# A change to a kernel

A Trainium2 kernel in raw Bass. Each change is traced through the code before it is run; then its result is given, and at the end why.

## The reference

~~~python
import numpy as np
import jax
import jax.numpy as jnp
def _softmax(x, axis=-1):
    return jax.nn.softmax(x, axis=axis)
def _gelu(x):
    return jax.nn.gelu(x, approximate=True)
def _silu(x):
    return jax.nn.silu(x)
def _sigmoid(x):
    return jax.nn.sigmoid(x)
def _layernorm(x, axis=-1, eps=1e-05):
    m = jnp.mean(x, axis=axis, keepdims=True)
    v = jnp.var(x, axis=axis, keepdims=True)
    return (x - m) / jnp.sqrt(v + eps)
def _scatter_add(tgt, idx, src, axis=0):
    return tgt.at[idx].add(src)
def _segment_sum(src, seg, n):
    return jax.ops.segment_sum(src, seg, n)
kernel_name = 'mk_gnn_preln_d2_gnn_r8_32da44'
def setup_inputs(seed: int=0):
    np.random.seed(seed)
    _w = jnp.asarray
    def _rec_inputs():
        import jax
        import jax.numpy as jnp
        _gk = jax.random.key(seed)
        x = -0.000202 + 1 * jax.random.normal(jax.random.fold_in(_gk, 1), (6250, 64), jnp.float32)
        src = jax.random.randint(jax.random.fold_in(_gk, 2), (200000,), 0, 6250, jnp.int32)
        dst = jax.random.randint(jax.random.fold_in(_gk, 3), (200000,), 0, 6250, jnp.int32)
        _o = jnp.argsort(dst, stable=True)
        src = src[_o]
        dst = dst[_o]
        edge_attr_64 = -8.16379e-05 + 0.999858 * jax.random.normal(jax.random.fold_in(_gk, 12), (200000, 64), jnp.float32)
        return (x, src, dst, edge_attr_64)
    x, src, dst, edge_attr_64 = _rec_inputs()
    def _L0_gnn_setup():
        import jax, jax.numpy as jnp
        import numpy as np
        N_NODES = 12500
        N_EDGES = 150000
        D = 64
        key = jax.random.key(seed)
        k1, k2, k3 = jax.random.split(key, 3)
        x = jax.random.normal(k1, (N_NODES, D), dtype=jnp.float32)
        edge_index = jax.random.randint(k2, (2, N_EDGES), 0, N_NODES, dtype=jnp.int64)
        W = jax.random.normal(k3, (D, D), dtype=jnp.float32) / np.sqrt(D)
        b = jnp.zeros((D,), dtype=jnp.float32)
        return {'x': x, 'edge_index': edge_index, 'W': W, 'b': b}
    _L0_gnn_all = _L0_gnn_setup()
    _L0_gnn_in = {k: v for k, v in _L0_gnn_all.items() if k in ('W', 'b')}
    del _L0_gnn_all
    def _L1_gnn_setup():
        import jax, jax.numpy as jnp
        import numpy as np
        N_NODES = 12500
        N_EDGES = 200000
        D = 64
        def _mlp(x, W1, b1, W2, b2):
            return jnp.dot(jax.nn.relu(jnp.dot(x, W1) + b1), W2) + b2
        key = jax.random.key(seed)
        ks = jax.random.split(key, 12)
        s = lambda fan_in: 1.0 / np.sqrt(fan_in)
        return {'node_x': jax.random.normal(ks[0], (N_NODES, D), jnp.float32), 'edge_x': jax.random.normal(ks[1], (N_EDGES, D), jnp.float32), 'sources': jax.random.randint(ks[2], (N_EDGES,), 0, N_NODES), 'targets': jax.random.randint(ks[3], (N_EDGES,), 0, N_NODES), 'msg_W1': jax.random.normal(ks[4], (3 * D, D), jnp.float32) * s(3 * D), 'msg_b1': jnp.zeros((D,), jnp.float32), 'msg_W2': jax.random.normal(ks[5], (D, D), jnp.float32) * s(D), 'msg_b2': jnp.zeros((D,), jnp.float32), 'upd_W1': jax.random.normal(ks[6], (2 * D, D), jnp.float32) * s(2 * D), 'upd_b1': jnp.zeros((D,), jnp.float32), 'upd_W2': jax.random.normal(ks[7], (D, D), jnp.float32) * s(D), 'upd_b2': jnp.zeros((D,), jnp.float32)}
    _L1_gnn_all = _L1_gnn_setup()
    _L1_gnn_in = {k: v for k, v in _L1_gnn_all.items() if k in ('msg_W1', 'msg_b1', 'msg_W2', 'msg_b2', 'upd_W1', 'upd_b1', 'upd_W2', 'upd_b2')}
    del _L1_gnn_all
    return {'x': x, 'src': src, 'dst': dst, 'edge_attr_64': edge_attr_64, 'L0_gnn_W': _L0_gnn_in['W'], 'L0_gnn_b': _L0_gnn_in['b'], 'L1_gnn_msg_W1': _L1_gnn_in['msg_W1'], 'L1_gnn_msg_b1': _L1_gnn_in['msg_b1'], 'L1_gnn_msg_W2': _L1_gnn_in['msg_W2'], 'L1_gnn_msg_b2': _L1_gnn_in['msg_b2'], 'L1_gnn_upd_W1': _L1_gnn_in['upd_W1'], 'L1_gnn_upd_b1': _L1_gnn_in['upd_b1'], 'L1_gnn_upd_W2': _L1_gnn_in['upd_W2'], 'L1_gnn_upd_b2': _L1_gnn_in['upd_b2']}
def reference(x, src, dst, edge_attr_64, L0_gnn_W, L0_gnn_b, L1_gnn_msg_W1, L1_gnn_msg_b1, L1_gnn_msg_W2, L1_gnn_msg_b2, L1_gnn_upd_W1, L1_gnn_upd_b1, L1_gnn_upd_W2, L1_gnn_upd_b2):
    import jax
    import jax.numpy as jnp
    def _L0_gnn_ref(x, edge_index, W, b):
        import jax, jax.numpy as jnp
        import numpy as np
        N_NODES = 12500
        N_EDGES = 150000
        D = 64
        n = x.shape[0]
        row, col = (edge_index[0], edge_index[1])
        ones = jnp.ones((edge_index.shape[1],), dtype=x.dtype)
        deg = jax.ops.segment_sum(ones, col, num_segments=n) + 1.0
        dis = jax.lax.rsqrt(deg)
        h = x @ W
        norm = dis[row] * dis[col]
        msg = h[row] * norm[:, None]
        agg = jax.ops.segment_sum(msg, col, num_segments=n)
        agg = agg + h * (dis * dis)[:, None]
        out = agg + b
        return x + jax.nn.gelu(out, approximate=False)
    def _L1_gnn_ref(node_x, edge_x, sources, targets, msg_W1, msg_b1, msg_W2, msg_b2, upd_W1, upd_b1, upd_W2, upd_b2):
        import jax, jax.numpy as jnp
        import numpy as np
        N_NODES = 12500
        N_EDGES = 200000
        D = 64
        def _mlp(x, W1, b1, W2, b2):
            return jnp.dot(jax.nn.relu(jnp.dot(x, W1) + b1), W2) + b2
        num_nodes = node_x.shape[0]
        source_x = jnp.take(node_x, sources, axis=0)
        target_x = jnp.take(node_x, targets, axis=0)
        message_in = jnp.concatenate((source_x, target_x, edge_x), axis=1)
        message_x = _mlp(message_in, msg_W1, msg_b1, msg_W2, msg_b2)
        agg = jax.ops.segment_sum(message_x, targets, num_segments=num_nodes)
        update_in = jnp.concatenate((agg, node_x), axis=1)
        return _mlp(update_in, upd_W1, upd_b1, upd_W2, upd_b2)
    edge_index = jnp.stack([src, dst])
    h = jnp.maximum(_layernorm(x, axis=-1), 0.0)
    x = x + _L0_gnn_ref(h, edge_index, L0_gnn_W, L0_gnn_b)
    h = jnp.maximum(_layernorm(x, axis=-1), 0.0)
    x = x + _L1_gnn_ref(h, edge_attr_64, src, dst, L1_gnn_msg_W1, L1_gnn_msg_b1, L1_gnn_msg_W2, L1_gnn_msg_b2, L1_gnn_upd_W1, L1_gnn_upd_b1, L1_gnn_upd_W2, L1_gnn_upd_b2)
    return x
_drawn_inputs = setup_inputs
def setup_inputs(seed=0):
    import zlib
    import numpy as np
    out = dict(_drawn_inputs(seed))
    spreads = {'L0_gnn_b': (0.0, 0.522),
     'L1_gnn_msg_b1': (0.0, 0.1),
     'L1_gnn_msg_b2': (0.0, 0.1),
     'L1_gnn_upd_b1': (0.0, 0.8),
     'L1_gnn_upd_b2': (0.0, 0.606)}
    factors = {}
    for name, (base, spread) in spreads.items():
        noise = np.random.default_rng([zlib.crc32(name.encode()), seed]).standard_normal(out[name].shape)
        drawn = base * np.exp(spread * noise) if base else spread * noise
        out[name] = jnp.asarray(drawn.astype(out[name].dtype))
    for name, factor in factors.items():
        out[name] = (out[name] * factor).astype(out[name].dtype)
    return out
~~~

## The kernel

This version passes the check below. Parts that the changes do not touch are left out, as marked.

~~~python
import concourse.bass as bass
from concourse import mybir
from concourse.alu_op_type import AluOpType as ALU
from contextlib import ExitStack
def gnn_two_layers(nc: bass.Bass, x, src, dst, edge_x, l0_w, l0_b, msg_w1, msg_b1, msg_w2, msg_b2,
                   upd_w1, upd_b1, upd_w2, upd_b2, out):
    f32, i32, bf16, fp16 = mybir.dt.float32, mybir.dt.int32, mybir.dt.bfloat16, mybir.dt.float16
    ACT = mybir.ActivationFunctionType
    AX = mybir.AxisListType.X
    N, D = x.shape
    E = src.shape[0]
    P = 128
    NB = 50
    NP = NB * P
    NFULL, NREST = N // P, N % P
    T = 8
    SB = T * P
    NSB = -(-E // SB)
# ... lines 19 to 21 left out
    CH = -(-E // (P * P))
    COLS = CH * P
    W = 64
    PASSES = -(-N // W)
# ... lines 26 to 45 stand in the diff
    ROW_BANK = (2, 5)
    assert NB % 2 == 0
# ... lines 48 to 82 left out
    def wide(ap, axis, n):
        shape = list(ap.shape)
        shape[axis] = n
        return ap.broadcast_to(shape)
    ctx = ExitStack()
    with ctx:
        def sb(name, shape, dt=f32):
            return ctx.enter_context(nc.sbuf_tensor(name, shape, dt))
# ... lines 91 to 95 left out
        iota_bw = sb("iota_bw", [P, BW])
        iota_w = iota_bw[:, 0:W]
        digit = sb("digit", [P, P, T], bf16)
# ... lines 99 to 123 left out
        base_fast = sb("base_fast", [P, NSB])
        base = sb("base", [P, NSB])
        base_i = sb("base_i", [1, NSB], i32)
        base_pass = sb("base_pass", [P, NSB])
        bad = sb("bad", [P, 1])
        general = sb("general", [P, 1])
# ... lines 130 to 140 left out
        X = sb("X", [P, NB, D])
        H = sb("H", [P, NB + 1, D])
        Y = sb("Y", [P, NB, D])
        Z = sb("Z", [P, NB, D])
        hT = sb("hT", [P, NB * P])
# ... lines 146 to 159 left out
        work = sb("work", [P, (HS + 1) * NPART * D // 2])
        gtab = work[:, :].bitcast(bf16).rearrange("p (h k d) -> p h k d", k=NPART, d=D)
        eo = work[:, 0:U * T * 2 * D].rearrange("p (u t d) -> p u t d", u=U, t=T)
        wb = sb("wb", [P, U, D])
        eoT = sb("eoT", [P, 2, T, P])
# ... lines 165 to 173 stand in the diff
        node_cmp = sb("node_cmp", [P, BLK])
        slot_cmp0 = sb("slot_cmp0", [P, CHUNKS])
# ... lines 176 to 179 left out
        key_of = raw[:, :, :].rearrange("p c e -> p (c e)")[:, 0:NSB * T].bitcast(f32)
        raw_flat = rawf[:, :, :].rearrange("p c e -> p (c e)")
        src_lo_i = raw_flat[:, 0:NSB * T].bitcast(i32)
        src_lo = raw_flat[:, 0:NSB * T // 2].bitcast(bf16)
        expand = rows[:, :, :, :].rearrange("p u t d -> p (u t d)")[:, 0:T * P].rearrange("p (q m) -> p q m", m=P)
        slot_i = sb("slot_i", [P, 1], i32)
# ... lines 186 to 201 stand in the diff
        o = NPT * BINS // 2
        bin_oh = acc[:, 0:o].bitcast(bf16).rearrange("p (q b t) -> p q b t", b=BINS, t=RT)
# ... lines 204 to 226 left out
        psum = ctx.enter_context(nc.psum_tensor("psum", [P, 8, 512], f32))
        s_const = sem("s_const")
# ... lines 229 to 292 left out
        counted = sem("counted")
# ... lines 294 to 296 left out
        placed = sem("placed")
# ... lines 298 to 389 left out
        def _(sp):
# ... lines 391 to 464 left out
            def load_window(s, k):
                b0 = sp.value_load(base_i[0:1, bass.ds(s, 1)], min_val=0, max_val=NP - W)
# ... lines 467 to 487 left out
            sp.wait_ge(s_bd, 16 * NCHUNK)
# ... lines 489 to 518 left out
            sp.wait_ge(s_gd, 16 * NCHUNK)
        @block.gpsimd
        def _(pool):
            nc.gpsimd.memset(ones[:, :], 1.0).then_inc(s_const, 1)
            nc.gpsimd.iota(iota_bw[:, :], [[1, BW]], base=0, channel_multiplier=0,
                           allow_small_or_imprecise_dtypes=True).then_inc(s_const, 1)
            nc.gpsimd.iota(digit[:, :, :], [[1, P], [0, T]], base=0, channel_multiplier=0,
                           allow_small_or_imprecise_dtypes=True).then_inc(s_const, 1)
            nc.gpsimd.memset(zeros[:, :], 0.0).then_inc(s_const, 1)
            nc.gpsimd.memset(ones_b[:, :], 1.0)
            pool.wait_ge(s_const, 1)
            nc.gpsimd.affine_select(out=ident[:, :], in_=ones[:, :], compare_op=ALU.is_equal, fill=0.0, base=0,
                                    pattern=[[-1, P]], channel_multiplier=1).then_inc(s_const, 1)
            nc.gpsimd.affine_select(out=first_row[:, :], in_=ones[:, :], compare_op=ALU.is_equal, fill=0.0, base=0,
                                    pattern=[[0, P]], channel_multiplier=1).then_inc(s_const, 1)
            nc.gpsimd.memset(base_pass[:, :], 0.0).then_inc(s_const, 1)
            nc.gpsimd.memset(eps_t[:, :], LN_EPS).then_inc(s_const, 1)
# ... lines 536 to 547 stand in the diff
            steps = [0]
            def link(ins):
                steps[0] += 1
                ins.then_inc(s_pool, 1)
                pool.wait_ge(s_pool, steps[0])
            link(nc.gpsimd.memset(ones_w[:, :], 1.0))
            link(nc.gpsimd.affine_select(out=before_me[:, :], in_=ones_w[:, :], compare_op=ALU.is_gt, fill=0.0, base=0,
                                         pattern=[[1, P]], channel_multiplier=-1))
            link(nc.gpsimd.affine_select(out=before_me[:, :], in_=before_me[:, :], compare_op=ALU.not_equal, fill=MARK, base=0,
                                         pattern=[[1, P]], channel_multiplier=-1))
# ... lines 558 to 564 left out
            G = nc.gpsimd
# ... lines 566 to 614 left out
            pool.wait_ge(s_gd, 16 * NCHUNK)
# ... lines 616 to 622 left out
            pool.wait_ge(counted, NCB * BT + BT)
# ... lines 624 to 626 left out
            G.tensor_tensor(chunk_src, chunk_src, wide(pe_src.rearrange("p (n c) -> p n c", c=1), 2, CHUNKS),
                            ALU.mult).then_inc(s_chunksrc, 1)
# ... lines 629 to 635 left out
            pool.wait_ge(s_ad[1], 16 * (NCHUNK - C_USED))
            gather_passes(1, passes1, range(U), added, a_dram)
        @block.vector
        def _(dve):
            chain = [0]
            def link(ins):
                chain[0] += 1
                ins.then_inc(s_v, 1)
                dve.wait_ge(s_v, chain[0])
            V = nc.vector
# ... lines 646 to 652 stand in the diff
            for c in range(0, CH, 4):
                m = min(4, CH - c)
                dve.wait_ge(s_tabT, c // 4 + 1)
                link(V.tensor_copy(dstf[:, c * P:(c + m) * P], psum[:, c // 4, 0:m * P]))
            V.memset(s1[:, :], 0.0).then_inc(s_dst_ready, 1)
# ... lines 658 to 667 stand in the diff
                link(V.scalar_tensor_tensor(bad[:, :], general[:, :], limit, bad[:, :], ALU.is_ge, ALU.add))
                link(V.tensor_reduce(general[:, :], ap[:, 0:whole], AX, ALU.min))
                link(V.scalar_tensor_tensor(bad[:, :], general[:, :], 0.0, bad[:, :], ALU.is_lt, ALU.add))
                if rest:
                    link(V.scalar_tensor_tensor(bad[0:rest, :], ap[0:rest, whole:whole + 1], 0.0, bad[0:rest, :],
                                                ALU.is_lt, ALU.add))
            rel2 = rel[:, :, :].rearrange("p s t -> p (s t)")
            tmp2 = tmp_e[:, :, :].rearrange("p s t -> p (s t)")
            dst2 = dstf[:, 0:NSB * T]
# ... lines 677 to 683 stand in the diff
            for c in range(0, CH, 4):
                m = min(4, CH - c)
                dve.wait_ge(s_tabT, (CH + 3) // 4 + c // 4 + 1)
                ins = V.tensor_copy(srci[:, c * P:(c + m) * P], psum[:, c // 4, 0:m * P])
            ins.then_inc(s_srci, 1)
            dve.wait_ge(s_srci, 1)
            link(V.tensor_scalar(src_lo_i, srci[:, 0:NSB * T], P - 1, None, ALU.bitwise_and))
# ... lines 691 to 697 stand in the diff
            link(V.tensor_scalar(bin_i, div_i, 10, None, ALU.logical_shift_right))
            V.tensor_scalar(chunk_i, bin_i, 1, None, ALU.logical_shift_right)
# ... lines 700 to 706 left out
            fast3 = wide(base_fast[:, :].rearrange("p (s t) -> p s t", t=1), 2, T)
            link(V.tensor_tensor(rel[:, :, :], dst3, fast3, ALU.subtract))
            check_edges(rel2, float(W))
# ... lines 710 to 745 stand in the diff
            link(V.tensor_copy(slot_cnt[:, 0:NBT], psum[:, 6, 128:128 + NBT]))
            passes = dve.value_load(passes_i[0:1, 0:1], min_val=1, max_val=PASSES)
            for g in range(CH):
# ... lines 749 to 756 left out
                V.tensor_tensor(one_hi[:, k, :, :], one_hi[:, k, :, :],
                                wide(slot_cnt[:, cols].rearrange("p (c t) -> p c t", c=1), 1, HI), ALU.mult).then_inc(s_slotoh, 1)
            dve.wait_ge(s_slothist, CH)
# ... lines 760 to 788 left out
            for q in range(NR // 2):
                dve.wait_ge(s_rank, q + 1)
                V.tensor_reduce(rank32[:, 2 * q * RT:2 * (q + 1) * RT].rearrange("p (a t) -> p a t", t=RT),
                                psum[:, 2 * (q % 2):2 * (q % 2) + 2, 0:BINS * RT].rearrange("p a (b t) -> p a t b", t=RT),
                                AX, ALU.max).then_inc(s_rankc, 1)
# ... lines 794 to 798 left out
            def layer_norm_relu(n):
# ... lines 800 to 803 left out
                V.tensor_reduce(s2[:, :], Z[:, :, :], AX, ALU.add).then_inc(s_var[n], 1)
                dve.wait_ge(s_std[n], 1)
                link(V.reciprocal(rstd[:, :], std[:, :]))
                V.scalar_tensor_tensor(H[:, 1:NB + 1, :], Y[:, :, :], 0.0, bc(rstd), ALU.max, ALU.mult).then_inc(s_hready[n], 1)
            def edge_pass_setup(r, layer):
# ... lines 809 to 813 left out
                V.tensor_tensor(rel[:, :, :], dst3, base3, ALU.subtract).then_inc(s_pass[layer], 1)
# ... lines 815 to 827 left out
            def scale_rows(c):
# ... lines 829 to 832 left out
                V.tensor_tensor(Y[:, rows_, :].rearrange("p (q a) d -> p a q d", a=2),
                                psum[:, ROW_BANK[c % 2]:ROW_BANK[c % 2] + 2, 0:m * D].rearrange("p a (q d) -> p a q d", d=D),
                                per, ALU.mult).then_inc(s_mmc, 1)
            def split_table(c, part_no):
                cols = slice(c * T, min(NB, c * T + T))
                if part_no == 1:
                    dve.wait_ge(s_hi, c + 1)
                    V.tensor_tensor(Z[:, cols, :], Y[:, cols, :], gtab[:, cols, 0, :], ALU.subtract).then_inc(s_split_v, 1)
                else:
                    dve.wait_ge(s_mid, c + 1)
                    link(V.tensor_tensor(Z[:, cols, :], Z[:, cols, :], gtab[:, cols, 1, :], ALU.subtract))
                    V.tensor_copy(gtab[:, cols, 2, :], Z[:, cols, :]).then_inc(s_tab3, 1)
            for c in range(NCHUNK + 2):
                if c < NCHUNK:
                    scale_rows(c)
                if 1 <= c <= NCHUNK:
                    split_table(c - 1, 1)
                if c >= 2:
                    split_table(c - 2, 2)
            dve.wait_ge(s_tab3, NCHUNK)
            dve.wait_ge(s_crowd, 1)
            link(V.tensor_scalar(crowded[:, :], psum[:, 4, 0:1], 0.5, None, ALU.is_ge))
            link(V.tensor_scalar(passes1_f[:, 0:1], general[0:1, :], float(PASSES - 1), 1.0, ALU.mult, ALU.add))
            link(V.tensor_scalar(passes1_f[:, 1:2], crowded[0:1, :], float(ROUNDS - 1), 1.0, ALU.mult, ALU.add))
            V.tensor_tensor(passes1_i[:, :], passes1_f[:, 0:1], passes1_f[:, 1:2], ALU.mult).then_inc(s_mode1, 1)
# ... lines 858 to 874 stand in the diff
                dve.wait_ge(acc_add[0], i * ADDS + place_ + 1)
                V.tensor_tensor(acc[0:D, bass.ds(b0, BW)], acc[0:D, bass.ds(b0, BW)], psum[0:D, 6, 0:BW],
                                ALU.add).then_inc(acc_add[0], 1)
            def own_terms(chunk, step, after):
# ... lines 879 to 882 left out
                if step < 2:
                    per = wide(dis[:, blocks].rearrange("p (b d) -> p b d", d=1), 2, D) if step == 0 else (
                        wide(b_l0[:, :].rearrange("p (b d) -> p b d", b=1), 1, n))
                    V.tensor_tensor(Y[:, blocks, :], Y[:, blocks, :], per, (ALU.mult, ALU.add)[step]).then_inc(s_own, 1)
# ... lines 887 to 889 left out
            def mixed_step(i, j, order):
                at, place_gathered, place_counted = order
                started = not isinstance(i, int) or i * MB + j >= 2
                if isinstance(i, int) and i * MB + j == OWN_AT[0]:
                    dve.wait_ge(s_wt, NWT * 16)
                    dve.wait_ge(s_gd, 16 * NCHUNK)
                for h, first in enumerate(OWN_AT if order is body else (0,)):
                    if j in (first, first + 2, first + 4):
                        chunk = i * len(OWN_AT) + h
# ... lines 899 to 905 stand in the diff
                if at[j] is not None:
                    dve.wait_ge(summed[0], i * MS + at[j] + 1)
                    window_onehots(i * MS + at[j] + S0, onehot0[:, at[j] % U]).then_inc(onehot[0], 1)
# ... lines 909 to 915 stand in the diff
                    V.tensor_tensor(acc[0:D, bass.ds(g0, W)], acc[0:D, bass.ds(g0, W)], psum[0:D, 7, 0:W],
# ... lines 917 to 924 left out
            for chunk in range(NMIX * len(OWN_AT) + 1, -(-NB // OWN)):
# ... lines 926 to 932 stand in the diff
            def all_gathered_passes():
                with dve.Fori(0, passes) as r:
# ... lines 935 to 939 left out
                    def step(i, k, last):
                        n = r * NSB + i * U + k
                        b0 = dve.value_load(base_i[0:1, bass.ds(i * U + k, 1)], min_val=0, max_val=NP - W)
# ... lines 943 to 973 left out
            def message_passes():
                with dve.Fori(0, passes1) as r:
# ... lines 976 to 1012 left out
                    def add_sums(i, k):
                        n = r * NSB + i * U + k
                        b0 = dve.value_load(base_i[0:1, bass.ds(i * U + k, 1)], min_val=0, max_val=NP - W)
# ... lines 1016 to 1085 left out
            def target_rows(c):
# ... lines 1087 to 1092 left out
                V.tensor_tensor(Z[:, cols, :], ps3[:, :, D:2 * D], b1, ALU.add).then_inc(s_bc, 1)
            def split_rows(c, part_no):
                cols = chunk(c)
                dve.wait_ge(s_hi if part_no == 1 else s_mid, NCHUNK + c + 1)
# ... lines 1097 to 1114 left out
            dve.wait_ge(s_tab3, 2 * NCHUNK)
# ... lines 1116 to 1120 left out
            for c in range(0, NB, T):
# ... lines 1122 to 1128 left out
                else:
                    V.tensor_tensor(Y[:, c:c + m, :], psum[:, banks.start, 0:m * D].rearrange("p (b d) -> p b d", d=D),
# ... lines 1131 to 1137 stand in the diff
            act.wait_ge(s_deg, 1)
            nc.scalar.activation(std[:, :], s2[:, :], ACT.Sqrt).then_inc(s_dsq, 1)
            sqrt_var(0)
            for c in range(NCHUNK + 2):
                if c < NCHUNK:
                    m = min(T, NB - c * T) // 2
                    act.wait_ge(s_tr, c + 1)
                    nc.scalar.activation(hT[:, c * 512:c * 512 + m * P], psum[:, c % 2, 0:m * P], ACT.Copy).then_inc(s_trc, 1)
                if 1 <= c <= NCHUNK:
                    cols = slice((c - 1) * T, min(NB, c * T))
                    act.wait_ge(s_mmc, c)
                    nc.scalar.activation(gtab[:, cols, 0, :], Y[:, cols, :], ACT.Copy).then_inc(s_hi, 1)
                if c >= 2:
                    cols = slice((c - 2) * T, min(NB, (c - 1) * T))
                    act.wait_ge(s_split_v, c - 1)
                    nc.scalar.activation(gtab[:, cols, 1, :], Z[:, cols, :], ACT.Copy).then_inc(s_mid, 1)
            act.wait_ge(s_wT, 1)
            for half in (slice(0, D), slice(D, 2 * D)):
                nc.scalar.activation(w_msg2T[:, half], psum[0:D, 7, 0:D], ACT.Copy).then_inc(s_wTc, 1)
            act.wait_ge(s_wT, 2)
            for half in (slice(0, D), slice(D, 2 * D)):
                nc.scalar.activation(w_agg[:, half], psum[:, 7, 128:128 + D], ACT.Copy).then_inc(s_wTc, 1)
                nc.scalar.activation(w_node[0:1, half], psum[0:1, 7, 256:256 + D], ACT.Copy).then_inc(s_wTc, 1)
# ... lines 1161 to 1164 left out
            nc.scalar.activation(code_rows[0:rest, NCODE - 1, :], psum[0:rest, 6, P:2 * P], ACT.Copy
                                 ).then_inc(s_codec, 1)
            def evacuate(i, j, order):
# ... lines 1168 to 1175 stand in the diff
                return slice(c * T, min(NB, c * T + T))
            for c in range(NCHUNK + 1):
                if c < NCHUNK:
                    act.wait_ge(s_gelu_in, c + 1)
                    nc.scalar.activation(Z[:, chunk(c), :], Z[:, chunk(c), :], ACT.Gelu).then_inc(s_gelu, 1)
                if c >= 1:
                    act.wait_ge(s_centred, c)
                    nc.scalar.activation(Z[:, chunk(c - 1), :], Y[:, chunk(c - 1), :], ACT.Square).then_inc(s_square, 1)
            act.wait_ge(s_var[1], NCHUNK)
# ... lines 1185 to 1190 left out
            def middle_part(c):
                act.wait_ge(s_split_v, NCHUNK + c + 1)
                nc.scalar.activation(atab[:, chunk(c), 1, :], split_rest[:, chunk(c), :], ACT.Copy).then_inc(s_mid, 1)
# ... lines 1194 to 1196 left out
            for c in range(NCHUNK):
# ... lines 1198 to 1204 left out
                nc.scalar.activation(atab[:, chunk(c), 0, :], ps3[:, :, 0:D], ACT.Copy).then_inc(s_hi, 1)
                nc.scalar.activation(Y[:, chunk(c), :], ps3[:, :, 0:D], ACT.Copy).then_inc(s_ac, 1)
# ... lines 1207 to 1212 left out
            with act.Fori(0, passes1) as r:
# ... lines 1214 to 1219 left out
                def copy_transposed(i, k):
# ... lines 1221 to 1223 left out
                    for h in range(2):
                        act.wait_ge(transposed, 2 * n + h + 1)
                        nc.scalar.activation(eoT[:, k % 2, h * 4:h * 4 + 4, :],
                                             psum[:, h, :].rearrange("p (t e) -> p t e", e=P), ACT.Copy).then_inc(eoT_ready, 1)
                def copy_slot_src(i, k):
# ... lines 1229 to 1231 left out
                    for part_no, cols in enumerate((slice(0, SPLIT), slice(SPLIT, SLOTS_G))):
                        act.wait_ge(slot_src_done, 2 * n + part_no + 1)
                        nc.scalar.activation(slot_src[:, k % 2, cols], psum[:, SPREAD_BANK[part_no], 0:cols.stop - cols.start],
                                             ACT.Copy).then_inc(slot_src_copied, 1)
# ... lines 1236 to 1259 left out
            for c in range(0, NP, 512):
                m = min(512, NP - c)
                q = c // 512
                half = slice(q % 2 * D, q % 2 * D + D)
                act.wait_ge(s_u2, q // 2 + 1)
                nc.scalar.activation(acc[half, c:c + m], psum[half, (q // 2) % 4, 0:m], ACT.Relu, bias=b_upd1[half, :]
                                     ).then_inc(s_u2c, 1)
# ... lines 1267 to 1273 stand in the diff
                    ins = TT.transpose(psum[:, c // 4, (c % 4) * P:(c % 4 + 1) * P], rawf[:, c, :], ident[:, :])
                    if c % 4 == 3 or c == CH - 1:
# ... lines 1276 to 1282 left out
            TT.matmul(psum[:, 5, 0:NSB], first_row[:, :], dstf[:, 0:NSB * T:T], start=True, stop=True).then_inc(s_tile0, 1)
# ... lines 1284 to 1286 left out
            index_transposes(1)
            pe.wait_ge(s_bad, 1)
# ... lines 1289 to 1295 stand in the diff
                    col = 128 + half * NHALF + b
                    ins = TT.matmul(psum[:, 6, col:col + 1], edge_slot[:, b, :], ones_b[:, :], start=True, stop=True)
# ... lines 1298 to 1314 left out
            TT.matmul(psum[:, 7, 0:1], ones[:, :], bad[:, :], start=True, stop=True).then_inc(s_hist, 1)
            pe.wait_ge(s_dis, 1)
            TT.transpose(psum[0:NB, 7, 0:P], cnt[:, :], ident[:, :]).then_inc(s_hist, 1)
# ... lines 1318 to 1342 left out
            def own_rows(c):
# ... lines 1344 to 1346 left out
                for b in range(c * T, min(NB, c * T + T)):
                    half = slice(b % 2 * D, b % 2 * D + D)
# ... lines 1349 to 1360 left out
            TT.transpose(psum[0:D, 7, 0:D], w_msg2[:, :], ident[0:D, 0:D]).then_inc(s_wT, 1)
            pe.wait_ge(s_wTc, 2)
            TT.matmul(psum[:, 7, 128:128 + D], w_msg2T[:, :], w_upd1[:, :], start=True, stop=True)
            TT.matmul(psum[0:1, 7, 256:256 + D], b_msg2[:, :], w_upd1[:, :], start=True, stop=True).then_inc(s_wT, 1)
            pe.wait_ge(s_wTc, 6)
            pe.wait_ge(s_code, 1)
            TT.matmul(psum[:, 4, 0:1], ones[:, :], far_max[:, :], start=True, stop=True).then_inc(s_crowd, 1)
# ... lines 1368 to 1374 left out
            pe.wait_ge(s_tab3, NCHUNK)
            for credited, n in ((counted, BT), (evacuated, 4), (multiplied, 2), (part_ready, 2), (summed[0], U), (acc_add[0], 1)):
                pe.sem_inc(credited, n)
            def multiply(i, j, q, of):
                if q == 0:
                    pe.wait_ge(evacuated, (i * MB + j) * BT + 4)
                    pe.wait_ge(part_ready, i * MB + j)
# ... lines 1382 to 1385 left out
                    ins.then_inc(multiplied, 1)
            def place(i, j, added_by):
# ... lines 1388 to 1394 stand in the diff
                if k >= 1:
                    pe.wait_ge(acc_add[0], i * ADDS + place_gathered[k - 1] + 2)
                elif not (isinstance(i, int) and i == 0):
                    pe.wait_ge(acc_add[0], i * ADDS + (body[1][MS - 1] + 2 - ADDS))
# ... lines 1399 to 1402 left out
            def mixed_step(i, j, order):
                at, place_gathered, place_counted = order
                first = isinstance(i, int) and i * MB + j
                for t in range(BT):
# ... lines 1407 to 1413 stand in the diff
                    if t == 4 and (not isinstance(i, int) or first >= 2):
# ... lines 1415 to 1446 left out
            def transpose_quad(q):
                if q == 0:
                    pe.wait_ge(s_gelu_in, NCHUNK)
# ... lines 1450 to 1483 left out
            with pe.Fori(0, passes1) as r:
# ... lines 1485 to 1515 left out
                def sum_messages(i, k):
# ... lines 1517 to 1521 left out
                    for t in range(T):
                        half = (t % 2) * D
# ... lines 1524 to 1627 left out
~~~

## The check

Each version is built for the chip and then run in the instruction-level simulator with its race detector on. The run must end, and the outputs must be finite and agree with the reference within bounds. A version can fail by a data race, a semaphore race, a deadlock, NaN or inf, wrong values, a read of memory that it has not written, or a refusal by the build. The simulator fills memory that was never written with NaN and refuses most reads of bytes that still belong to an earlier tile. The race detector takes semaphore waits and drains, with what follows from them, as order. Queue order serves between TensorE's matmuls and transposes, except in the row-tile case below; on another engine it does not order a compute instruction's write after an earlier compute instruction's read, whatever the distance. It also counts as data races, when nothing orders them, two engines on one PSUM bank and 32-partition quadrant, reads included; two matmuls from different row tiles of one tiling mode into one bank and quadrant; and two Pool instructions in which different Q7 cores both read or both write the same 16 partitions, the cores being counted from each operand's start partition. A wait on an engine's compute instruction covers its earlier compute instructions. Most reads of SBUF or PSUM bytes last written under another tensor's name are refused, padding included.

## Change 1, to the kernel above

~~~diff
--- before.py
+++ after.py
@@ -26,20 +26,27 @@
     HI = 50
     LN_EPS = 1e-5
     SLOTS = 8
+    DT = P // SLOTS
     HS = -(-N // P)
-    KEYS = HS * SLOTS
-    BT = P // SLOTS
+    KS = 7
+    BT = P // KS
+    USED = BT * KS
+    KEYS = HS * KS
+    KEY_ROW = KEYS + KEYS % 2
+    G = 6
+    NG = BT // G
     NPART = 3
     BW = 2 * W
-    MB, MS = 22, 16
-    NMIX = 3
-    MBR, MSR = 6, 4
+    MB, MS = 28, 24
+    NMIX = 2
+    MBR, MSR = 8, 4
     NCB = NMIX * MB + MBR
     S0 = NCB * BT // T
     assert S0 + NMIX * MS + MSR == NSB and MS % U == 0 and MSR % U == 0 and MB % 2 == 0 and MBR % 2 == 0
+    assert NG * G == BT and BT == 18 and NCB * BT % T == 0
     ADDS = MB + MS
     OWN = 7
-    OWN_AT = (3, 13)
+    OWN_AT = (3, 11, 19)
     assert NMIX * len(OWN_AT) * OWN < NB <= (NMIX * len(OWN_AT) + 1) * OWN + OWN
     NCHUNK = -(-NB // T)
     QUAD_BANK = (0, 1, 6, 7)
@@ -165,9 +172,10 @@
         onehot0 = eoT[:, :, :, :].rearrange("p a t e -> p (a t e)").rearrange("p (u t c) -> p u t c", u=U, t=T)
         msg = sb("msg", [P, 2, T, D])
         counts = hT[:, 0:HS * P].bitcast(bf16).rearrange("p (a h m) -> p a h m", a=2, h=HS)
-        keys = Z[:, :, :].rearrange("p b d -> p (b d)")[:, 0:BT * KEYS // 2].bitcast(fp16).rearrange("p (t k) -> p t k", t=BT)
+        keys = Z[:, :, :].rearrange("p b d -> p (b d)")[:, 0:BT * KEY_ROW // 2].bitcast(fp16).rearrange(
+            "p (t k) -> p t k", t=BT)
         digit16 = sb("digit16", [P, SLOTS_G], fp16)
-        key_digit = digit16[:, 0:KEYS]
+        key_digit = digit16[:, 0:KEY_ROW]
         before_me = sb("before_me", [P, P], bf16)
         ident16 = sb("ident16", [P, P], fp16)
         ones_w = sb("ones_w", [P, P], bf16)
@@ -186,16 +194,23 @@
         slot = sb("slot", [P, 1])
         slot_node = sb("slot_node", [P, CH * T])
         slot_tmp = sb("slot_tmp", [P, NCB])
-        slot_abs, slot_lo_f = (sb(n, [P, CH * T]) for n in ("slot_abs", "slot_lo_f"))
+        block_node = sb("block_node", [P, NCB])
+        block_base = sb("block_base", [P, NCB])
+        block_i = sb("block_i", [1, NCB], i32)
+        of_tile = sb("of_tile", [P, BT])
+        block_slot = sb("block_slot", [P, BT])
+        slot7 = sb("slot7", [P, 1])
+        slot_lo_f = sb("slot_lo_f", [P, CH * T])
         slot_abs_i, slot_lo_i = (sb(n, [P, CH * T], i32) for n in ("slot_abs_i", "slot_lo_i"))
         slot_lo_b, slot_hi_b, slot_cnt = (sb(n, [P, CH * T], bf16) for n in ("slot_lo_b", "slot_hi_b", "slot_cnt"))
-        edge_slot = work[:, 0:NSB * T // BT // 2 * P // 2].bitcast(bf16).rearrange("p (b m) -> p b m", m=P)
+        edge_slot = work[:, 0:NSB * T // DT // 2 * P // 2].bitcast(bf16).rearrange("p (b m) -> p b m", m=P)
         tile_rel = eoT[:, :, :, :].rearrange("p a t e -> p (a t e)")[:, 0:NSB * T]
         ones_b = sb("ones_b", [P, 1], bf16)
         part = sb("part", [P, 2, D])
         slot_oh = sb("slot_oh", [P, 2, BW])
         lo_hi = sb("lo_hi", [P, max(2 * (P + HI) * T, NPT * CHUNKS)], bf16)
         one_lo = lo_hi[:, 0:2 * P * T].rearrange("p (a m t) -> p a m t", a=2, t=T)
+        one_src = lo_hi[:, 0:BT * P].rearrange("p (a m t) -> p a m t", a=NG, t=G)
         one_hi = lo_hi[:, 2 * P * T:2 * (P + HI) * T].rearrange("p (a m t) -> p a m t", a=2, t=T)
         chunk_src = lo_hi[:, 0:NPT * CHUNKS].bitcast(fp16).rearrange("p (n c) -> p n c", c=CHUNKS)
         zeros = sb("zeros", [P, P], bf16)
@@ -536,12 +551,14 @@
             nc.gpsimd.iota(digit16[:, :], [[1, SLOTS_G]], base=0, channel_multiplier=0,
                            allow_small_or_imprecise_dtypes=True).then_inc(s_const, 1)
             nc.gpsimd.iota(slot_i[:, :], [[0, 1]], base=0, channel_multiplier=1).then_inc(s_const, 1)
+            nc.gpsimd.iota(block_slot[:, :], [[-KS, BT]], base=0, channel_multiplier=1,
+                           allow_small_or_imprecise_dtypes=True).then_inc(s_const, 1)
             nc.gpsimd.memset(expand, 1.0).then_inc(s_const, 1)
-            pool.wait_ge(s_const, 11)
+            pool.wait_ge(s_const, 12)
             nc.gpsimd.affine_select(out=expand.rearrange("p q (j s) -> p q j s", s=SLOTS),
                                     in_=expand.rearrange("p q (j s) -> p q j s", s=SLOTS),
                                     compare_op=ALU.is_equal, fill=0.0, base=0,
-                                    pattern=[[-BT, T], [-1, BT], [0, SLOTS]], channel_multiplier=1).then_inc(s_const, 1)
+                                    pattern=[[-DT, T], [-1, DT], [0, SLOTS]], channel_multiplier=1).then_inc(s_const, 1)
             nc.gpsimd.memset(w_ab[0:D, :], 0.0)
             nc.gpsimd.memset(rnd_no[:, :], 0.0)
             nc.gpsimd.memset(w_node[0:D, :], 0.0).then_inc(s_acc0, 1)
@@ -646,7 +663,11 @@
             V.memset(raw[:, CH - 1, :], -1000).then_inc(s_pad, 1)
             V.memset(X[:, NFULL:NB, :], 0.0).then_inc(s_pad, 1)
             link(V.memset(H[:, 0, :], 0.0))
-            dve.wait_ge(s_const, 12)
+            dve.wait_ge(s_const, 13)
+            link(V.tensor_scalar(of_tile[:, :], block_slot[:, :], 0.0, None, ALU.is_ge))
+            link(V.scalar_tensor_tensor(of_tile[:, :], block_slot[:, :], float(KS), of_tile[:, :], ALU.is_lt, ALU.mult))
+            link(V.tensor_tensor(block_slot[:, :], block_slot[:, :], of_tile[:, :], ALU.mult))
+            link(V.tensor_reduce(slot7[:, :], block_slot[:, :], AX, ALU.add))
             dve.wait_ge(s_raw[0], 48)
             link(V.tensor_copy(rawf[:, :, :], raw[:, :, :]))
             V.tensor_scalar(raw[:, CH - 1, :], iota_bw[:, :], float(N // P + 1), None, ALU.mult).then_inc(s_rawf, 1)
@@ -658,10 +679,10 @@
             link(V.tensor_scalar(slot_i[:, :], slot_i[:, :], SLOTS - 1, None, ALU.bitwise_and))
             link(V.tensor_copy(slot[:, :], slot_i[:, :]))
             link(V.memset(bad[:, :], 0.0))
-            def count_bad(t, ap, limit, op):
-                link(V.tensor_scalar(t, ap, limit, None, op))
-                link(V.tensor_reduce(general[:, :], t, AX, ALU.add))
-                link(V.tensor_tensor(bad[:, :], bad[:, :], general[:, :], ALU.add))
+            def count_bad(limit, op):
+                link(V.tensor_scalar(slot_tmp[0:USED, :], block_node[0:USED, :], limit, None, op))
+                link(V.tensor_reduce(general[0:USED, :], slot_tmp[0:USED, :], AX, ALU.add))
+                link(V.tensor_tensor(bad[0:USED, :], bad[0:USED, :], general[0:USED, :], ALU.add))
             def check_edges(ap, limit):
                 whole, rest = E // P, E % P
                 link(V.tensor_reduce(general[:, :], ap, AX, ALU.max))
@@ -677,7 +698,15 @@
             dve.wait_ge(s_tile0, 1)
             link(V.tensor_tensor(rel2, dst2, psum[:, 0:4, :].rearrange("p a e -> p (a e)")[:, 0:NSB * T], ALU.subtract))
             link(V.tensor_copy(tile_rel, rel2))
-            check_edges(rel2, float(SLOTS))
+            check_edges(rel2, float(KS))
+            first_nodes = psum[:, 0:4, :].rearrange("p a e -> p (a e)")[:, 0:NCB * BT]
+            by_block = tmp2[:, 0:NCB * BT].rearrange("p (b t) -> p b t", t=BT)
+            link(V.tensor_tensor(by_block, first_nodes.rearrange("p (b t) -> p b t", t=BT),
+                                 wide(of_tile[:, :].rearrange("p (b t) -> p b t", b=1), 1, NCB), ALU.mult))
+            V.tensor_copy(block_base[:, :], first_nodes.rearrange("p (b t) -> p b t", t=BT)[:, :, 0])
+            link(V.tensor_reduce(block_node[:, :], by_block, AX, ALU.add))
+            link(V.scalar_tensor_tensor(block_node[:, :], block_node[:, :], slot7[:, :], block_base[:, :], ALU.add, ALU.subtract))
+            V.tensor_copy(block_i[:, :], block_base[0:1, :])
             dve.wait_ge(s_raw[1], 48)
             dve.wait_ge(s_slots, 1)
             V.tensor_copy(rawf[:, :, :], raw[:, :, :]).then_inc(s_rawf, 1)
@@ -691,7 +720,7 @@
             link(V.tensor_copy(tmp2, src_lo_i))
             link(V.tensor_tensor(key_of, srci[:, 0:NSB * T], tmp2, ALU.subtract))
             link(V.tensor_copy(src_lo, tmp2))
-            link(V.scalar_tensor_tensor(key_of, key_of, float(SLOTS) / P, rel2, ALU.mult, ALU.add))
+            link(V.scalar_tensor_tensor(key_of, key_of, float(KS) / P, rel2, ALU.mult, ALU.add))
             pe_tiles = srci[:, 0:NSB * T].rearrange("p (s t) -> p s t", t=T)[:, :, PG:T]
             link(V.tensor_scalar(div_i.rearrange("p (s t) -> p s t", t=PT), pe_tiles, 7, None, ALU.logical_shift_right))
             link(V.tensor_scalar(div_i, div_i, float(1024 // BLK + 1), None, ALU.mult))
@@ -710,36 +739,33 @@
             node3 = slot_node[:, :].rearrange("p (c q) -> p c q", q=T)
             link(V.tensor_copy(node3, psum[:, 5, 256:256 + CH * T].rearrange("p (q c) -> p c q", q=T)))
             link(V.tensor_scalar(slot_node[:, :], slot_node[:, :], slot[:, :], None, ALU.add))
-            link(V.tensor_copy(slot_abs[:, :], slot_node[:, :]))
             link(V.tensor_copy(slot_abs_i[:, :], slot_node[:, :]))
-            block_base = base_fast[:, :].rearrange("p (b two) -> p b two", two=2)[:, 0:NCB, 0]
-            link(V.tensor_tensor(slot_node[:, 0:NCB], slot_node[:, 0:NCB], block_base, ALU.subtract))
-            count_bad(slot_tmp[:, :], slot_node[:, 0:NCB], float(BW), ALU.is_ge)
-            count_bad(slot_tmp[:, :], slot_node[:, 0:NCB], 0.0, ALU.is_lt)
+            count_bad(float(BW), ALU.is_ge)
+            count_bad(0.0, ALU.is_lt)
             V.memset(s1[:, :], 0.0).then_inc(s_bad, 1)
             dve.wait_ge(s_badp, 1)
             link(V.tensor_scalar(general[:, :], psum[:, 6, 0:1], 0.5, None, ALU.is_ge))
             link(V.tensor_scalar(fast[:, :], general[:, :], -1.0, 1.0, ALU.mult, ALU.add))
-            for t in (slot_node[:, 0:NCB], rel2):
+            for t in (block_node[:, :], rel2):
                 link(V.tensor_scalar(t, t, 1000.0, fast[:, :], ALU.add, ALU.mult))
                 link(V.tensor_scalar(t, t, -1000.0, None, ALU.add))
             link(V.tensor_copy(base_i[:, :], base_fast[0:1, :]))
             V.tensor_scalar(passes_i[:, :], general[0:1, :], float(PASSES - 1), 1.0, ALU.mult, ALU.add).then_inc(s_mode, 1)
             dve.wait_ge(s_mode, 1)
-            NBT = NSB * T // BT
-            slot_nodes = slot_abs[:, :]
+            NBT = NSB * T // DT
+            slot_nodes = slot_node[:, :]
             link(V.tensor_scalar(slot_lo_i[:, :], slot_abs_i[:, :], P - 1, None, ALU.bitwise_and))
             link(V.tensor_copy(slot_lo_f[:, :], slot_lo_i[:, :]))
             link(V.tensor_tensor(slot_nodes, slot_nodes, slot_lo_f[:, :], ALU.subtract))
             link(V.tensor_scalar(slot_hi_b[:, :], slot_nodes, 1.0 / P, None, ALU.mult))
             link(V.tensor_copy(slot_lo_b[:, :], slot_lo_f[:, :]))
-            slots3 = wide(iota_bw[:, 0:SLOTS].rearrange("p (t c) -> p t c", t=1), 1, NBT * BT // 2)
+            slots3 = wide(iota_bw[:, 0:SLOTS].rearrange("p (t c) -> p t c", t=1), 1, NBT * DT // 2)
             for half in range(2):
                 if half:
                     dve.wait_ge(s_slotcnt, 1)
-                c0 = half * NBT * BT // 2
+                c0 = half * NBT * DT // 2
                 V.tensor_tensor(edge_slot.rearrange("p b (t c) -> p (b t) c", c=SLOTS),
-                                wide(tile_rel[:, c0:c0 + NBT * BT // 2].rearrange("p (t c) -> p t c", c=1), 2, SLOTS), slots3,
+                                wide(tile_rel[:, c0:c0 + NBT * DT // 2].rearrange("p (t c) -> p t c", c=1), 2, SLOTS), slots3,
                                 ALU.is_equal).then_inc(s_edgeslot, 1)
             dve.wait_ge(s_slotcnt, 2)
             link(V.memset(slot_cnt[:, :], 0.0))
@@ -858,17 +884,17 @@
             dve.wait_ge(s_mode1, 1)
             passes = dve.value_load(passes_i[0:1, 0:1], min_val=1, max_val=PASSES)
             def count_onehots(i, j, g):
-                tile = i * MB * BT + j * BT + g * T
-                dve.wait_ge(counted, tile + T)
-                V.tensor_tensor(one_lo[:, g, :, :], digit[:, :, :],
-                                wide(src_lo[:, bass.ds(tile, T)].rearrange("p (c t) -> p c t", c=1), 1, P), ALU.is_equal)
-                for t in range(T):
-                    V.tensor_scalar(keys[:, g * T + t, :], key_digit[:, :], key_of[:, bass.ds(tile + t, 1)], None,
+                tile = i * MB * BT + j * BT + g * G
+                dve.wait_ge(counted, tile + G)
+                V.tensor_tensor(one_src[:, g, :, :], digit[:, :, 0:G],
+                                wide(src_lo[:, bass.ds(tile, G)].rearrange("p (c t) -> p c t", c=1), 1, P), ALU.is_equal)
+                for t in range(G):
+                    V.tensor_scalar(keys[:, g * G + t, :], key_digit[:, :], key_of[:, bass.ds(tile + t, 1)], None,
                                     ALU.is_equal).then_inc(key_ready, 1)
             def slot_sums(i, j):
-                V.tensor_scalar(slot_oh[:, j % 2, :], iota_bw[:, :], slot_node[:, bass.ds(i * MB + j - 2, 1)], None, ALU.is_equal)
+                V.tensor_scalar(slot_oh[:, j % 2, :], iota_bw[:, :], block_node[:, bass.ds(i * MB + j - 2, 1)], None, ALU.is_equal)
                 dve.wait_ge(multiplied, i * MB + j + 1)
-                V.tensor_reduce(part[:, j % 2, :], psum[:, 4 + j % 2, 0:NPART * D].rearrange("p (k d) -> p d k", d=D), AX,
+                V.tensor_reduce(part[0:USED, j % 2, :], psum[0:USED, 4 + j % 2, 0:NPART * D].rearrange("p (k d) -> p d k", d=D), AX,
                                 ALU.add).then_inc(part_ready, 1)
             def add_counted(i, j, b0, place_):
                 dve.wait_ge(placed, i * MB + j - 1)
@@ -899,7 +925,7 @@
                         step = (j - first) // 2
                         own_terms(chunk, step, chunk * 3 + 1 if step == 1 else None)
                 if started:
-                    b0 = dve.value_load(base_i[0:1, bass.ds((i * MB + j - 2) * 2, 1)], min_val=0, max_val=NP - BW)
+                    b0 = dve.value_load(block_i[0:1, bass.ds(i * MB + j - 2, 1)], min_val=0, max_val=NP - BW)
                 came = at[j - 1] if j else None
                 if came is not None:
                     g0 = dve.value_load(base_i[0:1, bass.ds(i * MS + came + S0, 1)], min_val=0, max_val=NP - W)
@@ -909,7 +935,8 @@
                 count_onehots(i, j, 0)
                 if started:
                     slot_sums(i, j)
-                count_onehots(i, j, 1)
+                for g in range(1, NG):
+                    count_onehots(i, j, g)
                 if came is not None:
                     dve.wait_ge(summed[0], i * MS + came + U + 1)
                     dve.wait_ge(acc_add[0], i * ADDS + place_gathered[came] + 1)
@@ -926,7 +953,7 @@
                 for step in range(3):
                     own_terms(chunk, step, chunk * 3 + 1 if step == 1 else None)
             for j in range(2):
-                b0 = dve.value_load(base_i[0:1, (NCB + j - 2) * 2:(NCB + j - 2) * 2 + 1], min_val=0, max_val=NP - BW)
+                b0 = dve.value_load(block_i[0:1, NCB + j - 2:NCB + j - 1], min_val=0, max_val=NP - BW)
                 slot_sums(NMIX, MBR + j)
                 add_counted(NMIX, MBR + j, b0, MBR + MSR + j)
             dve.wait_ge(acc_add[0], NMIX * ADDS + MBR + MSR + 3)
@@ -1131,7 +1158,7 @@
                                     X[:, c:c + m, :], ALU.add).then_inc(s_u3c, 1)
         @block.scalar
         def _(act):
-            act.wait_ge(s_const, 12)
+            act.wait_ge(s_const, 13)
             def sqrt_var(n):
                 act.wait_ge(s_var[n], 1)
                 nc.scalar.activation(std[:, :], s2[:, :], ACT.Sqrt, bias=eps_t[:, :], scale=1.0 / D).then_inc(s_std[n], 1)
@@ -1168,8 +1195,8 @@
                 act.wait_ge(multiplied, i * MB + j + 1)
                 for t in range(BT):
                     act.wait_ge(counted, i * MB * BT + j * BT + t + 1 + BT)
-                    nc.scalar.activation(counts[:, j % 2, :, t * SLOTS:(t + 1) * SLOTS],
-                                         psum[:, t % 4, 0:KEYS].rearrange("p (h m) -> p h m", m=SLOTS), ACT.Copy
+                    nc.scalar.activation(counts[:, j % 2, :, t * KS:(t + 1) * KS],
+                                         psum[:, (j * BT + t) % 4, 0:KEYS].rearrange("p (h m) -> p h m", m=KS), ACT.Copy
                                          ).then_inc(evacuated, 1)
             mixed_bodies(act, evacuate)
             def chunk(c):
@@ -1267,7 +1294,7 @@
         @block.tensor
         def _(pe):
             TT = nc.tensor
-            pe.wait_ge(s_const, 12)
+            pe.wait_ge(s_const, 13)
             def index_transposes(n):
                 pe.wait_ge(s_rawf, n + 1)
                 for c in range(CH):
@@ -1289,7 +1316,7 @@
             TT.matmul(psum[:, 6, 0:1], ones[:, :], bad[:, :], start=True, stop=True).then_inc(s_badp, 1)
             pe.wait_ge(s_mode, 1)
             passes = pe.value_load(passes_i[0:1, 0:1], min_val=1, max_val=PASSES)
-            NHALF = NSB * T // BT // 2
+            NHALF = NSB * T // DT // 2
             for half in range(2):
                 pe.wait_ge(s_edgeslot, half + 1)
                 for b in range(NHALF):
@@ -1388,7 +1415,7 @@
                 pe.wait_ge(part_ready, i * MB + j + 1)
                 if not isinstance(i, int) or i * MB + j >= 3:
                     pe.wait_ge(acc_add[0], i * ADDS + added_by)
-                TT.matmul(psum[0:D, 6, 0:BW], part[:, j % 2, :], slot_oh[:, j % 2, :], start=True, stop=True).then_inc(placed, 1)
+                TT.matmul(psum[0:D, 6, 0:BW], part[0:USED, j % 2, :], slot_oh[0:USED, j % 2, :], start=True, stop=True).then_inc(placed, 1)
             def sum_gathered(i, k, place_gathered):
                 pe.wait_ge(onehot[0], i * MS + k + 1)
                 pe.wait_ge(gathered[0][k % U], 16 * T * (i * (MS // U) + k // U + 1))
@@ -1407,7 +1434,7 @@
                     tile = i * MB * BT + j * BT + t
                     pe.wait_ge(key_ready, tile + 1)
                     pe.wait_ge(evacuated, tile + 1)
-                    TT.matmul(psum[:, t % 4, 0:KEYS], one_lo[:, t // T, :, t % T], keys[:, t, :],
+                    TT.matmul(psum[:, (j * BT + t) % 4, 0:KEYS], one_src[:, t // G, :, t % G], keys[:, t, 0:KEYS],
                               start=True, stop=True).then_inc(counted, 1)
                     if t >= 2 and (not isinstance(i, int) or first >= 1):
                         multiply(i, j, t - 2, BT - 2)
~~~

### Trace

1. The hunks, in order.
- Constants: `KS = 7`, `BT = 18`, `USED = 126`, `G = 6`, new `MB, MS, NMIX, MBR`, three `OWN_AT` entries, and `DT = 16` for the old tile grouping.
- Allocations: `keys` uses `KEY_ROW`. New tensors are `block_node`, `block_base`, `block_i`, `of_tile`, `block_slot` and `slot7`. `slot_abs` goes, and `one_src` views `lo_hi`.
- Pool: one more iota on `s_const`, with waits 12 and 13, and `expand` uses `DT`.
- DVE setup: builds `of_tile` and `slot7`, then `block_node` from PSUM banks 0 to 2. `check_edges` gets 7, the key factor is 7/128, and `count_bad` uses rows 0:126.
- DVE body: groups of six, `part[0:USED]`, and `block_i` for bases.
- ACT: evacuates seven columns per tile from bank `(j * BT + t) % 4`.
- PE: the same bank rule, `one_src`, and `place` over 126 rows.

2. Constants. HS = ceil(6250/128) = 49, so KEYS = 343 and KEY_ROW = 344. NCB = 2*28+8 = 64 and S0 = 64*18/8 = 144. 144+48+4 = 196 = NSB, and 1152 % 8 = 0. OWN: 2*3*7 = 42 < 50 <= 56, so chunks 0 to 5 run in bodies, 6 in the remainder at j = 0, 2, 4, and 7 in the tail loop. Body steps reach j = 23 < 28. The assertions hold; U is unseen, and 24 and 4 must divide by it as 16 and 4 did.

3. Sizes. `keys` needs 18*172 = 3096 words of Z's 3200. One bank holds 343 fp32 of 512. `one_src` needs 2304 elements, while `lo_hi` has at least 2*178*8 = 2848. `by_block` takes 1152 of 1568 columns. New tensors add about 0.9 KB and `slot_abs` returns 416 bytes. The SBUF total cannot be formed.

4. Does `s_const` still add up? The iota on `block_slot` brings the increments before `pool.wait_ge(s_const, 12)` to twelve, since `expand`'s memset was within 11 before. The affine_select supplies the thirteenth. DVE, ACT and PE wait for 13, so `block_slot` is written before DVE reads it.

5. Are slot numbers right? `block_slot[p,t] = p - 7t`. `of_tile` is 1 for 0 <= p-7t < 7. At p = 0 only t = 0 qualifies; at p = 125, 125-119 = 6 qualifies at t = 17; at p = 126 the value is 7, so none does. `slot7` is p mod 7 for used rows. `block_node` is then first node of the tile + slot - `block_base`, which is the window column. Each dependent instruction is linked. The unlinked copy to `block_base` precedes the linked reduce, whose wait covers it. The copy to `block_i` precedes many later linked waits before any `value_load`.

6. Could PE overwrite banks 0 to 3 while these reads go on? `index_transposes(1)` waits `s_rawf` 2, incremented by the DVE copy after the linked readers. Each tensor_tensor has at most one PSUM tensor input, legal under the Trainium skill's page on PSUM.

7. Does the seven-node limit force the slow path wrongly? A 128-edge tile averages four nodes. An offset of 7 needs six whole nodes between the ends holding at most 126 edges where 192 are expected, which is very unlikely. If it happens, `check_edges(rel2, 7)` sends the kernel to the general mode. Blocks span about 72 nodes, below 128. Bases reach about 4600, inside `NP - BW` = 6272.

8. Key: (src - lo) is a multiple of 128, so times 7/128 it is exactly 7*hi. The maximum is 48*7+6 = 342, exact in fp16. ACT maps it with m = 7, matching counts column t*7 + slot and row 7t + slot in `block_node`.

9. `slot_node` is now changed in place by `slot_nodes - slot_lo_f`. `slot_abs_i` was copied before, linked, and `slot_sums` has moved to `block_node`. The histogram still uses 8 slots and `DT`, which contain rel < 7. Unprinted uses of `slot_node` cannot be judged.

10. One-hot reuse. `counted` is credited 18. Before group g of block n, DVE waits tile+6, a real count of tile-12. The group last held tiles tile-18 to tile-13, so all are multiplied. First trip: tile 0 waits 6 against credit 18. Block 1, g=2: tile 30 waits for 18 real, block 0 entirely. The last tile start, 1146, waits 1134. These waits never need PE's current block, so they close no cycle.

11. Count banks. Tile 17 uses bank 1 and tile 18 bank 18%4 = 2. PE waits `evacuated` tile+1 with credit 4, so tile-4, the bank's former owner, is gone. A body has 504 tiles, divisible by 4, so omitting i keeps the rotation. ACT uses the same expression and waits `counted` tile+1+18. Old `t % 4` would collide at BT = 18; the new form does not.

12. `multiply` at q=0 waits (n)*18+4, all previous tiles evacuated. It runs q = 0 to 15 with `of` 16. ACT's `multiplied` n+1, credit 2, frees `counts[n%2]`. `place` at t=4 needs only key group 0, and DVE issues `slot_sums` right after that group. No loop of waits appears. The gather schedule for 24 in 28 comes from lines left out.

13. Who writes `counts` columns 126 and 127? ACT now writes only 0 to 125 of each h. Lines 1382 to 1385, the multiply itself, are left out; a full-width stationary operand would read those two. For a=0 they lie at fp32 words h*64+63 <= 3135 of `hT`, which the layer transposes filled up to 3200. For a=1 they lie at 3136+h*64+63, beyond 3200 from h=1 on. No printed line writes there. Other views of `hT` may stand in lines left out.

14. Would such columns spoil a result? A stationary column feeds only its own output partition, so junk stays in PSUM rows 126 and 127. `psum[0:USED, ...]`, `part[0:USED, ...]` and `slot_oh[0:USED, ...]` exclude both rows before the contraction over partitions. Values are safe. What stays open is whether the read is refused or NaN is reported on the way; the deciding lines are unseen.

15. `chunk_src` shares `lo_hi` with `one_src`. Pool waits `counted` 64*18+18, which is every count matmul, before the printed multiply of `chunk_src`. That closes the larger overlap.

16. Weighing. Indices, credits, bank rotation and slot algebra agree. The riskiest access is the stationary read of `counts` columns 126 and 127; its effect is closed by `part[0:USED, j % 2, :]`, while its legality rests on lines not printed. No printed line proves a fault, so a pass is forecast with considerable doubt; a failure would most likely be the unwritten read or its NaN.

Verdict before the run: it passes the check (chance of passing: 56 in 100).

### Result

The version produced NaN or inf.

~~~text
NonfiniteError: hT has 1 nan elements, 0.006103515625%
~~~

## Trying a fix

Step 13 found the fault: `counts` columns 126 and 127 have no writer. One NaN at 0.0061% means 16384 elements of `hT`, likely one 128 by 128 stationary read; the low half of a stale fp32 word can be a bf16 NaN. The try zeroes both columns, here on ACT, since the multiply is unprinted.

~~~diff
--- before.py
+++ after.py
@@ -1199,4 +1199,8 @@
                                          psum[:, (j * BT + t) % 4, 0:KEYS].rearrange("p (h m) -> p h m", m=KS), ACT.Copy
                                          ).then_inc(evacuated, 1)
+            act.wait_ge(counted, BT + 1)
+            for a in range(2):
+                nc.scalar.activation(counts[:, a, :, USED:P],
+                                     zeros[:, 0:HS * (P - USED)].rearrange("p (h m) -> p h m", m=P - USED), ACT.Copy)
             mixed_bodies(act, evacuate)
             def chunk(c):
~~~

Each half gets 98 zeros per partition, from a tensor 128 wide. The added wait equals the first evacuation's wait, so it adds no cycle and follows the layer's reads of `hT`. PE's later waits on `evacuated` cover both writes. Evacuations never touch these columns. The remaining risk is an unprinted view of `hT`, or a second fault in left-out lines that this NaN hid. Chance of passing: 80 in 100.

The patched version passed the check.

The run confirms that zeros in the two columns remove the NaN; the patched version was not run on a chip. That the multiply reads all 128 columns is the try's guess at left-out lines, and it fits the pass. The patch quiets the check and changes no value that is used. It keeps the whole change and adds no order beyond the first evacuation's own wait on `counted`, only two ACT instructions.

## Why change 1 failed

For a plain matmul, a check for NaN judges every element that an operand reads, whether or not its product is kept. Before the change, 16 tiles of 8 columns filled each block of `counts`; 18 tiles of 7 fill 126. By the Trainium skill's page on TensorE, a matmul is `lhsT.T @ rhs`, so the other two reach only discarded rows. The zeros change no used value: only the checker objects, and a chip was not run.

The trace in hindsight. Steps 13 and 14 reached the place, and step 16 rightly named it the riskiest access but forecast a pass. Step 13 took the a=0 words as filled and looked for trouble beyond word 3200 in a=1. It did not ask what fp32 bytes mean under `.bitcast(bf16)`: column 126 is the low half of a word, effectively arbitrary bits, and over 128 partitions and 49 blocks some NaN pattern is nearly to be expected. The first half used is a=0.

Step 14 closed the values correctly through `part[0:USED, j % 2, :]`, but left open whether NaN would be reported on the way. In the failing version, narrowing to `USED` is printed for `part`, `slot_oh` and the PSUM read, and nothing printed clears `counts`. The patched version does so.

To carry over. When a repacking leaves columns of a view unwritten, check what an operand of full width would read there: memory never written is NaN in the simulator, and fp32 leftovers seen as bf16 can be NaN. Discarding the output rows keeps the values right but does not satisfy a check for NaN on operands.
